# A change to a kernel

A Trainium2 kernel in raw Bass. Each change is traced through the code before it is run; then its result is given, and at the end why.

## The inputs

The reference program's inputs, by name, type and shape:

~~~text
L0_attn_x: float32 [4, 512, 128]
L0_attn_wq: float32 [1024, 128]
L0_attn_bq: float32 [1024]
L0_attn_wk: float32 [1024, 128]
L0_attn_bk: float32 [1024]
L0_attn_wv: float32 [1024, 128]
L0_attn_bv: float32 [1024]
L0_attn_wo: float32 [128, 1024]
L0_attn_bo: float32 [128]
L0_ffn_keys: float32 [16, 128]
L0_ffn_w1: float32 [16, 512, 128]
L0_ffn_b1: float32 [16, 512]
L0_ffn_w2: float32 [16, 128, 512]
L0_ffn_b2: float32 [16, 128]
L0_ffn_rw: float32 [16, 128]
L0_ffn_rb: float32 [16]
L0_c: float32 [4, 128]
L0_wmod: float32 [128, 768]
~~~

## The kernel

This version passes the check below. Parts that the changes do not touch are left out, as marked.

~~~python
import concourse.bass as bass
from concourse import mybir
from contextlib import ExitStack
B, S, E = 4, 512, 128
H, DH = 16, 64
HP = H * DH // 128
TOK = B * S
NT = TOK // 128
QT = S // 128
NX, F, TOPK = 16, 512, 4
FT = F // 128
UNITS = HP * B
WS = 16.0
SCORE_SCALE = DH ** -0.5
EPS = 1e-5
NEG = -1.0e30
FAR = 3.0e38
def adaln_block(nc, x, c_t, wmod, w_qkv, b_qk, bv_rows, wo_t, bo_rows, keys_t, rw_t, rb_row, w1_t, b1_t, w2_t, b2,
                cos_sin, causal, identity, out):
    f32, f16 = mybir.dt.float32, mybir.dt.float16
    ALU = mybir.AluOpType
    ACT = mybir.ActivationFunctionType
    AX = mybir.AxisListType
    ds = bass.ds
    with ExitStack() as ctx:
        def sb(name, shape, dt=f32):
            return ctx.enter_context(nc.sbuf_tensor(name, shape, dt))
        def sem(name):
            return ctx.enter_context(nc.semaphore(name))
        x_tok = sb("x_tok", [128, NT, E])
        big = sb("big", [128, UNITS * S])
        vo = big[:, :].rearrange("p (g b i d) -> p g b i d", g=HP, b=B, i=QT)
        w_raw = big[:, 0:3 * 1024]
        xn = big[:, UNITS * S - NT * E:UNITS * S].rearrange("p (t e) -> p t e", t=NT)
        h_f32 = sb("h_f32", [128, TOK])
        h_hi = sb("h_hi", [128, TOK], f16)
        h_lo = sb("h_lo", [128, TOK], f16)
        w_hi = sb("w_hi", [128, 3, 1024], f16)
        w_lo = sb("w_lo", [128, 3, 1024], f16)
        wo_sb = sb("wo_sb", [128, HP, E])
        ident = sb("ident", [128, 128])
        mask = sb("mask", [128, S])
        rope = sb("rope", [128, 2, S])
        bqk = sb("bqk", [128, 2, HP])
        bqk_now = sb("bqk_now", [128, 2])
        bv_b = sb("bv_b", [128, 1024])
        bo_b = sb("bo_b", [128, E])
        c_col = sb("c_col", [128, B])
        c_tmp = sb("c_tmp", [128, B])
        silu_c = sb("silu_c", [128, B])
        silu_b = sb("silu_b", [128, B, 128])
        wm = sb("wm", [128, 6, 128])
        mod_t = sb("mod_t", [128, 4, B])
        gate_a = sb("gate_a", [128, B, E])
        gate_b = sb("gate_b", [128, B, E])
        sign_t = sb("sign_t", [128, B, E])
# ... lines 57 to 70 left out
        pt_sb = [[sb(f"pt_sb{s}{a}", [128, S]) for a in range(2)] for s in range(2)]
        row_max = [sb(f"row_max{v}", [128, 2 * QT]) for v in range(2)]
        row_sum = [sb(f"row_sum{v}", [128, 2 * QT]) for v in range(2)]
        row_inv = sb("row_inv", [128, QT, 2])
        waited = sb("waited", [128, QT + 2])
        ot_t = [pt_sb[n // 2][n % 2] for n in range(4)]
        o_mid = [sb(f"o_mid{v}", [128, S]) for v in range(2)]
        h_sq = rot_c + rot_s
        k_t = sb("k_t", [128, NX])
# ... lines 80 to 97 left out
        def carve(cols, dt=f32):
            words = cols if dt == f32 else cols // 2
            ap = big[:, at[0]:at[0] + words]
            at[0] += words
            return ap if dt == f32 else ap.bitcast(dt)
# ... lines 103 to 109 left out
        weighted = [carve(S) for _ in range(2)]
        assert at[0] <= UNITS * S - NT * E
        bank = [ctx.enter_context(nc.psum_tensor(f"bank{n}", [128, 512], f32)) for n in range(8)]
        ld_x, ld_c, ld_w, ld_k, ld_b = sem("ld_x"), sem("ld_c"), sem("ld_w"), sem("ld_k"), sem("ld_b")
        consts, silu_e, silu_v, mod_mm, mod_ev = sem("consts"), sem("silu_e"), sem("silu_v"), sem("mod_mm"), sem("mod_ev")
        split_hi, split_lo = sem("split_hi"), sem("split_lo")
        dve_own = sem("dve_own")
        ln_var, ln_rstd, ln_xn, ln_tr, ln_f32, ln_hi, ln_lo = (sem(n) for n in (
            "ln_var", "ln_rstd", "ln_xn", "ln_tr", "ln_f32", "ln_hi", "ln_lo"))
        v_mm, v_ev = sem("v_mm"), sem("v_ev")
        proj_mm, raw_done, bias_here, swapped, sin_done, cos_done, rot_sum, qk_hi_done, qk_lo_done = (sem(n) for n in (
            "proj_mm", "raw_done", "bias_here", "swapped", "sin_done", "cos_done", "rot_sum", "qk_hi_done", "qk_lo_done"))
        score_mm, masked, exp_done, pt_mm, pt_a, pt_b, pv_mm, o_ev = (sem(n) for n in (
            "score_mm", "masked", "exp_done", "pt_mm", "pt_a", "pt_b", "pv_mm", "o_ev"))
        ot_mm, wo_mm, wo_ev = sem("ot_mm"), sem("wo_mm"), sem("wo_ev")
        ot_ev = [sem("ot_ev0"), sem("ot_ev1")]
        sq_done, kw_done, logit_mm, logit_ev, shifted, gexp, gates_done, gt_mm, gt_ev, b2_mm, acc_set = (
            sem(n) for n in ("sq_done", "kw_done", "logit_mm", "logit_ev", "shifted", "gexp", "gates_done",
                             "gt_mm", "gt_ev", "b2_mm", "acc_set"))
# ... lines 129 to 131 left out
            "up_mm", "gelu_done", "g_hi_a", "g_split", "down_mm", "weigh", "acc_add"))
        wx_hi_done, b1_here = sem("wx_hi_done"), sem("b1_here")
        o_ev_inv, kw_own, g_hi_v = sem("o_ev_inv"), sem("kw_own"), sem("g_hi_v")
        gate_ev, b2_ws = sem("gate_ev"), sem("b2_ws")
        fin, stored = sem("fin"), sem("stored")
        def before(hp, b, i, back):
            g = (b * QT + i) - back
            return (hp, g // QT, g % QT) if g >= 0 else (hp - 1, B + g // QT, g % QT)
        LAG = 3
        def ahead(hp, b):
            return (hp, b + 2) if b + 2 < B else (hp + 1, b + 2 - B)
        block = ctx.enter_context(nc.Block())
        @block.sync
        def _(sp):
            sp.dma_start(x_tok[:, :, :], x.rearrange("(t p) e -> p t e", p=128)).then_inc(ld_x, 16)
            sp.dma_start(ident[:, :], identity).then_inc(ld_c, 16)
            sp.dma_start(c_col[:, :], c_t).then_inc(ld_c, 16)
            sp.dma_start(wm[:, :, :], wmod.rearrange("p (m e) -> p m e", m=6)).then_inc(ld_c, 16)
            sp.dma_start(w_raw, w_qkv).then_inc(ld_w, 16)
            sp.dma_start(wo_sb[:, :, :], wo_t.rearrange("p (g e) -> p g e", g=HP)).then_inc(ld_w, 16)
            sp.dma_start(bv_b[:, :], bv_rows).then_inc(ld_b, 16)
            sp.dma_start(rope[:, :, :], cos_sin).then_inc(ld_b, 16)
            sp.dma_start(bqk[:, :, :], b_qk).then_inc(ld_b, 16)
            sp.dma_start(mask[:, :], causal).then_inc(ld_b, 16)
            sp.dma_start(bo_b[:, :], bo_rows).then_inc(ld_b, 16)
            sp.dma_start(k_t[:, :], keys_t).then_inc(ld_k, 16)
            sp.dma_start(rw_sb[:, :], rw_t).then_inc(ld_k, 16)
            sp.dma_start(rb_sb[:, :], rb_row).then_inc(ld_k, 16)
            sp.dma_start(b2_sb[:, :], b2).then_inc(ld_k, 16)
            sp.dma_start(b1_sb[:, :, :], b1_t).then_inc(ld_k, 16)
            for e in range(2):
                if e == 0:
                    sp.wait_ge(proj_mm, 2 * UNITS)
                else:
                    sp.wait_ge(ot_mm, B * HP)
                sp.dma_start(wx_raw[e][:, 0:F], w1_t[e, :, :]).then_inc(wx_ld[e], 16)
                sp.dma_start(wx_raw[e][:, F:2 * F], w2_t[e, :, :]).then_inc(wx_ld[e], 16)
            with sp.Fori(1, NX // 2) as pair:
                for e in range(2):
                    sp.wait_ge(wx_split, pair * 2 + (e - 1))
                    sp.dma_start(wx_raw[e][:, 0:F], w1_t[ds(pair * 2 + e, 1), :, :].squeeze(0)).then_inc(wx_ld[e], 16)
                    sp.dma_start(wx_raw[e][:, F:2 * F], w2_t[ds(pair * 2 + e, 1), :, :].squeeze(0)).then_inc(wx_ld[e], 16)
            for b in range(B):
                sp.wait_ge(fin, b + 1)
                sp.dma_start(out[b * S:(b + 1) * S, :].rearrange("(t p) e -> p t e", p=128),
                             acc[:, b * QT:(b + 1) * QT, :]).then_inc(stored, 16)
            sp.wait_ge(stored, 16 * B)
        @block.tensor
        def _(pe):
            mm = nc.tensor.matmul
            def three(dst, a_hi, a_lo, b_hi, b_lo, first=True, last=True):
                mm(dst, a_hi, b_hi, start=first, stop=False)
                mm(dst, a_hi, b_lo, start=False, stop=False)
                return mm(dst, a_lo, b_hi, start=False, stop=last)
            pe.wait_ge(ld_c, 48)
            pe.wait_ge(silu_v, 1)
            for n, m in enumerate((0, 1, 3, 4)):
                last = mm(bank[0][:, n * B:(n + 1) * B], wm[:, m, :], silu_c[:, :], start=True, stop=True)
            last.then_inc(mod_mm, 1)
            for n, m in enumerate((2, 5)):
                for b in range(B):
                    last = mm(bank[1 + n][:, b * E:(b + 1) * E], silu_b[:, b, :], wm[:, m, :], start=True, stop=True)
                last.then_inc(mod_mm, 1)
            def ln_transposes(ln, b):
                pe.wait_ge(ln_xn, ln * B + b + 1)
                if ln == 1 and b:
                    pe.wait_ge(ln_f32, B + b)
                for i in range(QT):
                    last = nc.tensor.transpose(bank[6 if ln else 4 + b][:, i * 128:(i + 1) * 128],
                                               xn[:, b * QT + i, :], ident[:, :])
                last.then_inc(ln_tr, 1)
            for b in range(B):
                ln_transposes(0, b)
            pe.wait_ge(ln_lo, B)
            pe.wait_ge(split_lo, 3)
            def values_in(b, first=False):
                for i in range(QT):
                    for part in range(2):
                        k = 2 * i + part
                        if not first:
                            pe.wait_ge(v_ev, b * 8 + (k - 7))
                        rows = ds(b * S + i * 128, 128)
                        cols = slice(part * 512, part * 512 + 512)
                        three(bank[k][:, :], h_hi[:, rows], h_lo[:, rows], w_hi[:, 2, cols], w_lo[:, 2, cols]).then_inc(v_mm, 1)
            pe.wait_ge(gate_ev, 2)
            values_in(0, first=True)
            with pe.Fori(1, B) as b:
                values_in(b)
            def project(hp, b, m):
                u = hp * B + b
                if m > 0 or not (isinstance(u, int) and u == 0):
                    pe.wait_ge(raw_done, u * 2 + m)
                toks = slice(b * S, (b + 1) * S)
                cols = ds(hp * 128, 128)
                three(bank[0][:, :], w_hi[:, m, cols], w_lo[:, m, cols], h_hi[:, toks], h_lo[:, toks]).then_inc(proj_mm, 1)
            def scores(hp, b, i):
                u = hp * B + b
                v = b
                if i == 0:
# ... lines 231 to 267 left out
            def group(hp, first=False, final=False):
                for b in range(B):
                    for i in range(QT):
                        scores(hp, b, i)
                        if i % 2 == 0 and not (final and b >= B - 2):
                            project(*ahead(hp, b), i // 2)
                        if i == 1 and not (first and b == 0):
                            values(*before(hp, b, i, LAG + 2))
                        if not (first and b == 0 and i < LAG):
                            transposes(*before(hp, b, i, LAG))
                        if i > 0 and not (first and b == 0):
                            values(*before(hp, b, i, LAG + 1))
            pe.wait_ge(v_ev, 2 * NT)
            for b in range(2):
                for m in range(2):
                    project(0, b, m)
            group(0, first=True)
            with pe.Fori(1, HP - 1) as hp:
                group(hp)
# ... lines 287 to 292 left out
            def out_transposes(n):
                b, hp = divmod(n, HP)
                if n >= 4:
                    pe.wait_ge(ot_ev[n % 2], (n - 4) // 2 + 1)
                for i in range(QT):
                    last = nc.tensor.transpose(bank[n % 4][:, i * 128:(i + 1) * 128], vo[:, hp, b, i, :], ident[:, :])
                last.then_inc(ot_mm, 1)
            def out_product(n):
                b, hp = divmod(n, HP)
                pe.wait_ge(ot_ev[n % 2], n // 2 + 1)
                if hp == 0 and b >= 2:
                    pe.wait_ge(wo_ev, b - 1)
                for i in range(QT):
                    toks = slice(i * 128, (i + 1) * 128)
                    last = mm(bank[4 + b % 2][:, toks], ot_t[n % 4][:, toks], wo_sb[:, hp, :],
                              start=hp == 0 and i == 0, stop=hp == HP - 1, skip_group_check=True)
                last.then_inc(wo_mm, 1)
            def logits(b):
                pe.wait_ge(kw_done, 1)
                pe.wait_ge(ln_f32, B + b + 1)
                pe.wait_ge(sq_done, b + 1)
                for t in range(b * QT, (b + 1) * QT):
# ... lines 315 to 401 left out
            down(NX - 1, 1, B - 1)
        @block.scalar
        def _(act):
            act.wait_ge(ld_c, 48)
            nc.scalar.activation(c_tmp[:, :], c_col[:, :], ACT.Exp, scale=-1.0).then_inc(silu_e, 1)
            act.wait_ge(ld_w, 32)
            for m in range(3):
                nc.scalar.activation(w_hi[:, m, :], w_raw[:, m * 1024:(m + 1) * 1024], ACT.Copy, scale=WS).then_inc(split_hi, 1)
            def ln_round(ln, b):
                act.wait_ge(ln_f32, ln * B + b + 1)
                toks = slice(b * S, (b + 1) * S)
                nc.scalar.activation(h_hi[:, toks], h_f32[:, toks], ACT.Copy).then_inc(ln_hi, 1)
            for b in range(B):
                ln_round(0, b)
            def qk_round(hp, b, m):
                act.wait_ge(rot_sum, (hp * B + b) * 2 + (m + 1))
                nc.scalar.activation(qk_hi[m][b], rot[m][:, :], ACT.Copy).then_inc(qk_hi_done, 1)
            def fetch_bias(hp):
                nc.scalar.activation(bqk_now[:, :], bqk[:, :, ds(hp, 1)].squeeze(2), ACT.Copy).then_inc(bias_here, 1)
            def unscale(hp, b, m):
                u = hp * B + b
                act.wait_ge(bias_here, hp + 1)
                if not (isinstance(u, int) and u == 0):
                    act.wait_ge(rot_sum, u * 2 + (m - 1))
                act.wait_ge(proj_mm, u * 2 + (m + 1))
                nc.scalar.activation(raw[m][:, :], bank[0][:, :], ACT.Identity, bias=bqk_now[:, m:m + 1],
                                     scale=1.0 / WS).then_inc(raw_done, 1)
# ... lines 429 to 436 left out
            def evacuate(hp, b, i):
                act.wait_ge(pt_mm, ((hp * B + b) * QT + i) * 2 + 1)
                n = (i + 1) * 128
                nc.scalar.activation(pt_sb[i % 2][0][:, 0:n], bank[2][:, 0:n], ACT.Copy).then_inc(pt_a, 1)
            def group(hp, first=False, final=False):
                for b in range(B):
                    for i in range(QT):
                        exps(hp, b, i)
                        if not (first and b == 0 and i < LAG):
                            evacuate(*before(hp, b, i, LAG))
                        if i == 0 and b == 2 and not final:
                            fetch_bias(hp + 1)
                        if i % 2 == 0 and not (final and b >= B - 2):
                            unscale(*ahead(hp, b), i // 2)
                        if i == 3 and not (final and b >= B - 2):
                            qk_round(*ahead(hp, b), 0)
                        if i == 1 and not (first and b == 0) and not (final and b == B - 1):
                            qk_round(*((hp, b + 1) if b + 1 < B else (hp + 1, 0)), 1)
            act.wait_ge(ld_b, 80)
            fetch_bias(0)
            for b in range(2):
                for m in range(2):
                    unscale(0, b, m)
                    qk_round(0, b, m)
            group(0, first=True)
            with act.Fori(1, HP - 1) as hp:
                group(hp)
# ... lines 464 to 466 left out
            def round_weights(e, w):
                act.wait_ge(wx_ld[w], (e - w) * 16 + 32)
                if not (isinstance(e, int) and e < 2):
                    act.wait_ge(down_mm, e * B - B)
                nc.scalar.activation(wx_hi[w], wx_raw[w], ACT.Copy, scale=WS).then_inc(wx_hi_done, 1)
            def gate_exp(b):
                act.wait_ge(shifted, b + 1)
                tiles = gates[:, b * QT:(b + 1) * QT, :]
                nc.scalar.activation(tiles, tiles, ACT.Exp).then_inc(gexp, 1)
            round_weights(0, 0)
            for k in range(B + 1):
                for j in range(0, HP, 2):
                    n = k * HP + j
                    if k < B:
                        act.wait_ge(ot_mm, n + 1)
                        if n >= 4:
                            act.wait_ge(wo_mm, n - 3)
                        nc.scalar.activation(ot_t[n % 4][:, :], bank[n % 4][:, :], ACT.Copy).then_inc(ot_ev[0], 1)
                    if j == 4 and k >= 2:
                        gate_exp(k - 2)
                    if j == 6 and k:
                        act.wait_ge(ln_f32, B + k)
                        nc.scalar.activation(h_sq[k - 1][:, :], h_f32[:, (k - 1) * S:k * S], ACT.Square).then_inc(sq_done, 1)
                        ln_round(1, k - 1)
# ... lines 491 to 523 left out
        def _(dve):
            own = [0]
            def step(ins):
                own[0] += 1
                ins.then_inc(dve_own, 1)
                dve.wait_ge(dve_own, own[0])
# ... lines 530 to 532 left out
            v.memset(half[:, :], -0.5).then_inc(consts, 1)
            v.memset(ws_col[:, :], WS).then_inc(consts, 1)
            v.memset(logit[:, :, NX:NX + 4], -FAR).then_inc(consts, 1)
            dve.wait_ge(silu_e, 1)
            step(v.tensor_scalar_add(c_tmp[:, :], c_tmp[:, :], 1.0))
            step(v.reciprocal(c_tmp[:, :], c_tmp[:, :]))
            step(v.tensor_tensor(silu_c[:, :], c_col[:, :], c_tmp[:, :], ALU.mult))
            v.tensor_copy(silu_b[:, :, :], silu_c[:, :].unsqueeze(2).broadcast_to([128, B, 128])).then_inc(silu_v, 1)
            def ln_statistics(ln, b):
                tiles = range(b * QT, (b + 1) * QT)
                for t in tiles:
                    v.bn_stats(stats[:, t, :], x_tok[:, t, :]).then_inc(dve_own, 1)
                own[0] += QT
                dve.wait_ge(dve_own, own[0])
                for t in tiles:
                    v.bn_aggr(mv[:, t, :], stats[:, t, :]).then_inc(dve_own, 1)
                own[0] += QT
                dve.wait_ge(dve_own, own[0])
                v.tensor_scalar_add(var_e[:, b * QT:(b + 1) * QT], mv[:, b * QT:(b + 1) * QT, 1], EPS).then_inc(ln_var, 1)
            def ln_normalise(ln, b):
                dve.wait_ge(ln_rstd, ln * B + b + 1)
                for t in range(b * QT, (b + 1) * QT):
                    last = v.tensor_scalar(xn[:, t, :], x_tok[:, t, :], mv[:, t, 0:1], rstd[:, t:t + 1],
                                           ALU.subtract, ALU.mult)
                last.then_inc(ln_xn, 1)
            def ln_modulate(ln, b):
                dve.wait_ge(ln_tr, ln * B + b + 1)
                v.tensor_scalar(h_f32[:, b * S:(b + 1) * S], bank[6 if ln else 4 + b][:, :], mod_t[:, 2 * ln + 1, b:b + 1],
                                mod_t[:, 2 * ln, b:b + 1], ALU.mult, ALU.add).then_inc(ln_f32, 1)
            def ln_low(ln, b):
                dve.wait_ge(ln_hi, ln * B + b + 1)
                toks = slice(b * S, (b + 1) * S)
                v.tensor_tensor(h_lo[:, toks], h_f32[:, toks], h_hi[:, toks], ALU.subtract).then_inc(ln_lo, 1)
            dve.wait_ge(ld_x, 16)
            for b in range(B):
                ln_statistics(0, b)
            for b in range(B):
                ln_normalise(0, b)
            dve.wait_ge(mod_mm, 1)
            v.tensor_copy(mod_t[:, :, :], bank[0][:, 0:4 * B].rearrange("p (m b) -> p m b", m=4)).then_inc(mod_ev, 1)
            dve.wait_ge(mod_ev, 1)
            v.tensor_scalar_add(mod_t[:, 1, :], mod_t[:, 1, :], 1.0).then_inc(mod_ev, 1)
            v.tensor_scalar_add(mod_t[:, 3, :], mod_t[:, 3, :], 1.0).then_inc(mod_ev, 1)
            dve.wait_ge(mod_ev, 3)
            for b in range(B):
                ln_modulate(0, b)
            for b in range(B):
                ln_low(0, b)
            for n, gate in enumerate((gate_a, gate_b)):
                dve.wait_ge(mod_mm, n + 2)
                src = bank[1 + n][:, :].rearrange("p (b e) -> p b e", b=B)
                step(v.tensor_copy(gate[:, :, :], src))
                step(v.tensor_scalar(sign_t[:, :, :], gate[:, :, :], 0.0, 2.0, ALU.is_ge, ALU.mult))
                step(v.scalar_tensor_tensor(gate[:, :, :], gate[:, :, :], -1.0, gate[:, :, :], ALU.mult, ALU.max))
                step(v.tensor_scalar_max(gate[:, :, :], gate[:, :, :], 0.25))
                v.scalar_tensor_tensor(gate[:, :, :], sign_t[:, :, :], -1.0, gate[:, :, :], ALU.add, ALU.mult).then_inc(gate_ev, 1)
            for m in range(3):
                dve.wait_ge(split_hi, m + 1)
                v.scalar_tensor_tensor(w_lo[:, m, :], w_raw[:, m * 1024:(m + 1) * 1024], WS, w_hi[:, m, :],
                                       ALU.mult, ALU.subtract).then_inc(split_lo, 1)
            dve.wait_ge(ld_b, 80)
            dve.wait_ge(split_lo, 3)
            dve.wait_ge(ln_xn, B)
            big_v = big[:, :].rearrange("p (g r) -> p g r", g=HP)
            with dve.Fori(0, B) as b:
                for i in range(QT):
                    for part in range(2):
                        dve.wait_ge(v_mm, b * 8 + (2 * i + part + 1))
                        v.scalar_tensor_tensor(
                            big_v[:, part * 4:part * 4 + 4, ds(b * S + i * 128, 128)],
                            bank[2 * i + part][:, :].rearrange("p (g d) -> p g d", g=4), 1.0 / WS,
                            bv_b[:, part * 512:part * 512 + 512].rearrange("p (g d) -> p g d", g=4),
                            ALU.mult, ALU.add).then_inc(v_ev, 1)
            neighbours = [p ^ 1 for p in range(32)]
            def rotate(hp, b, m):
                n = (hp * B + b) * 2 + m
                if not (isinstance(n, int) and n < 2):
                    dve.wait_ge(rot_sum, n - 1)
                dve.wait_ge(raw_done, n + 1)
                v.memset(waited[:, QT + m:QT + m + 1], 0.0)
                v.stream_shuffle(rot_s[m][:, :], raw[m][:, :], neighbours).then_inc(swapped, 1)
                dve.wait_ge(swapped, n + 1)
                v.tensor_tensor(rot_s[m][:, :], rot_s[m][:, :], rope[:, 1, :], ALU.mult).then_inc(sin_done, 1)
# ... lines 616 to 624 left out
            def evacuate(hp, b, i):
                dve.wait_ge(pt_mm, ((hp * B + b) * QT + i) * 2 + 2)
                n = (i + 1) * 128
                v.tensor_copy(pt_sb[i % 2][1][:, 0:n], bank[3][:, 0:n]).then_inc(pt_b, 1)
            def invert(hp, b):
                u = hp * B + b
                dve.wait_ge(exp_done, u * 8 + 8)
                v.reciprocal(row_inv[:, :, :], row_sum[b % 2][:, :].rearrange("p (i a) -> p i a", a=2)).then_inc(o_ev_inv, 1)
# ... lines 633 to 639 left out
            def group(hp, first=False, final=False):
                for b in range(B):
                    for i in range(QT):
                        if i == 0 and not (first and b < 2):
                            output(*before(hp, b, 0, 2 * QT)[:2])
                        mask_and_max(hp, b, i)
                        if i == 2 and not (first and b == 0):
                            invert(*before(hp, b, 0, QT)[:2])
                        if i % 2 == 1 and not (final and b >= B - 2):
                            rotate(*ahead(hp, b), i // 2)
                        if not (first and b == 0 and i < LAG):
                            evacuate(*before(hp, b, i, LAG))
            for b in range(2):
                for m in range(2):
                    rotate(0, b, m)
            group(0, first=True)
            with dve.Fori(1, HP - 1) as hp:
                group(hp)
# ... lines 658 to 660 left out
                evacuate(HP - 1, B - 1, i)
            invert(HP - 1, B - 1)
            output(HP - 1, B - 1)
            dve.wait_ge(ld_k, 80)
            v.scalar_tensor_tensor(k_w[:, :], k_t[:, :], 2.0, rw_sb[:, :], ALU.mult, ALU.add).then_inc(kw_own, 1)
            v.scalar_tensor_tensor(k_neg[:, :], k_t[:, :], -1.0, k_t[:, :], ALU.mult, ALU.mult).then_inc(kw_done, 1)
            v.tensor_scalar(b2_sb[:, :], b2_sb[:, :], WS, None, ALU.mult).then_inc(b2_ws, 1)
            def add_attention(b):
                dve.wait_ge(wo_mm, (b + 1) * HP)
                mid = o_mid[b % 2][:, :].rearrange("p (i e) -> p i e", i=QT)
                every = [128, QT, E]
                tiles = x_tok[:, b * QT:(b + 1) * QT, :]
                step(v.scalar_tensor_tensor(mid, bank[4 + b % 2][:, :].rearrange("p (i e) -> p i e", i=QT), 0.0,
                                            bo_b[:, :].unsqueeze(1).broadcast_to(every), ALU.add, ALU.add))
                step(v.tensor_tensor(mid, mid, gate_a[:, b, :].unsqueeze(1).broadcast_to(every), ALU.mult))
                v.tensor_tensor(tiles, tiles, mid, ALU.add).then_inc(wo_ev, 1)
                dve.wait_ge(wo_ev, b + 1)
            def choose(b):
# ... lines 679 to 696 left out
            def weights_of(b):
# ... lines 698 to 702 left out
                step(v.reciprocal(total, total))
                v.scalar_tensor_tensor(part, part, 1.0 / WS, total.unsqueeze(2).broadcast_to([128, QT, NX]),
                                       ALU.mult, ALU.mult).then_inc(gates_done, 1)
            for k in range(B + 1):
                for j in range(1, HP, 2):
                    n = k * HP + j
                    if k < B:
                        dve.wait_ge(ot_mm, n + 1)
                        if n >= 4:
                            dve.wait_ge(wo_mm, n - 3)
                        v.tensor_copy(ot_t[n % 4][:, :], bank[n % 4][:, :]).then_inc(ot_ev[1], 1)
                    if j == 1 and k:
                        add_attention(k - 1)
                        ln_statistics(1, k - 1)
# ... lines 717 to 781 left out
        def _(pool):
# ... lines 783 to 788 left out
            def rotated(hp, b, m):
# ... lines 790 to 796 left out
                if not (isinstance(n, int) and n < 2):
                    pool.wait_ge(qk_lo_done, n - 1)
                g.tensor_tensor(rot[m][:, :], rot_c[m][:, :], rot_s[m][:, :], ALU.add).then_inc(rot_sum, 1)
                pool.wait_ge(qk_hi_done, n + 1)
                g.tensor_tensor(qk_lo[m][b], rot[m][:, :], qk_hi[m][b], ALU.subtract).then_inc(qk_lo_done, 1)
            for b in range(B):
                rsqrt(0, b)
            pool.wait_ge(ld_b, 80)
            for b in range(B):
                for m in range(2):
                    rotated(0, b, m)
# ... lines 808 to 839 left out
_OUTS = [((TOK, E), 'float32')]
def kernel(**inputs):
# ... lines 842 to 844 left out
    def arr(name):
        return np.asarray(inputs[name])
    wq, wk, wv = arr("L0_attn_wq"), arr("L0_attn_wk"), arr("L0_attn_wv")
    bq, bk = arr("L0_attn_bq"), arr("L0_attn_bk")
    laid = {
        "x": arr("L0_attn_x").reshape(TOK, E),
        "c_t": arr("L0_c").T,
        "wmod": arr("L0_wmod"),
        "w_qkv": np.concatenate([w.T for w in (wq, wk, wv)], axis=1),
        "b_qk": np.stack([v.reshape(HP, 128).T for v in (bq, bk)], axis=1),
        "bv_rows": np.broadcast_to(arr("L0_attn_bv"), (128, H * DH)),
        "wo_t": arr("L0_attn_wo").T.reshape(HP, 128, E).transpose(1, 0, 2).reshape(128, HP * E),
        "bo_rows": np.broadcast_to(arr("L0_attn_bo"), (128, E)),
        "keys_t": arr("L0_ffn_keys").T,
# ... lines 859 to 876 left out
    for name, a in laid.items():
        a = np.ascontiguousarray(a)
        arrays[f"in_{name}"] = a
        aps[name] = nc.dram_tensor(f"in_{name}", a.shape, mybir.dt.from_np(a.dtype), kind="ExternalInput").ap()
    out = nc.dram_tensor("out_0", (TOK, E), mybir.dt.float32, kind="ExternalOutput").ap()
    adaln_block(nc, out=out, **aps)
# ... lines 883 to 885 left out
~~~

## The check

Each version is built for the chip and then run in the instruction-level simulator with its race detector on. The run must end, and the outputs must be finite and agree with the reference within bounds. A version can fail by a data race, a semaphore race, a deadlock, NaN or inf, wrong values, a read of memory that it has not written, or a refusal by the build. The simulator fills memory that was never written with NaN and refuses most reads of bytes that still belong to an earlier tile.

## Change 1, to the kernel above

~~~diff
--- before.py
+++ after.py
@@ -15,7 +15,7 @@
 EPS = 1e-5
 NEG = -1.0e30
 FAR = 3.0e38
-def adaln_block(nc, x, c_t, wmod, w_qkv, b_qk, bv_rows, wo_t, bo_rows, keys_t, rw_t, rb_row, w1_t, b1_t, w2_t, b2,
+def adaln_block(nc, x, c_t, wmod, w_qkv, b_qk, bv_t, wo_t, bo_rows, keys_t, rw_t, rb_row, w1_t, b1_t, w2_t, b2,
                 cos_sin, causal, identity, out):
     f32, f16 = mybir.dt.float32, mybir.dt.float16
     ALU = mybir.AluOpType
@@ -43,7 +43,10 @@
         rope = sb("rope", [128, 2, S])
         bqk = sb("bqk", [128, 2, HP])
         bqk_now = sb("bqk_now", [128, 2])
-        bv_b = sb("bv_b", [128, 1024])
+        bv_col = sb("bv_col", [128, HP])
+        bv_wide = sb("bv_wide", [128, HP, 128])
+        wo_halves = bv_wide[:, :, :].rearrange("p g e -> p (g e)").bitcast(f16)
+        wo_hi, wo_lo = (wo_halves[:, n * HP * E:(n + 1) * HP * E] for n in range(2))
         bo_b = sb("bo_b", [128, E])
         c_col = sb("c_col", [128, B])
         c_tmp = sb("c_tmp", [128, B])
@@ -73,7 +76,8 @@
         row_sum = [sb(f"row_sum{v}", [128, 2 * QT]) for v in range(2)]
         row_inv = sb("row_inv", [128, QT, 2])
         waited = sb("waited", [128, QT + 2])
-        ot_t = [pt_sb[n // 2][n % 2] for n in range(4)]
+        ot_hi = [pt_sb[n // 2][n % 2][:, :].bitcast(f16)[:, 0:S] for n in range(4)]
+        ot_lo = [pt_sb[n // 2][n % 2][:, :].bitcast(f16)[:, S:2 * S] for n in range(4)]
         o_mid = [sb(f"o_mid{v}", [128, S]) for v in range(2)]
         h_sq = rot_c + rot_s
         k_t = sb("k_t", [128, NX])
@@ -110,19 +114,24 @@
         weighted = [carve(S) for _ in range(2)]
         assert at[0] <= UNITS * S - NT * E
         bank = [ctx.enter_context(nc.psum_tensor(f"bank{n}", [128, 512], f32)) for n in range(8)]
-        ld_x, ld_c, ld_w, ld_k, ld_b = sem("ld_x"), sem("ld_c"), sem("ld_w"), sem("ld_k"), sem("ld_b")
+        ld_c, ld_wm, ld_k, ld_b = sem("ld_c"), sem("ld_wm"), sem("ld_k"), sem("ld_b")
         consts, silu_e, silu_v, mod_mm, mod_ev = sem("consts"), sem("silu_e"), sem("silu_v"), sem("mod_mm"), sem("mod_ev")
         split_hi, split_lo = sem("split_hi"), sem("split_lo")
         dve_own = sem("dve_own")
         ln_var, ln_rstd, ln_xn, ln_tr, ln_f32, ln_hi, ln_lo = (sem(n) for n in (
             "ln_var", "ln_rstd", "ln_xn", "ln_tr", "ln_f32", "ln_hi", "ln_lo"))
-        v_mm, v_ev = sem("v_mm"), sem("v_ev")
+        ld_x = [sem(f"ld_x{b}") for b in range(B)]
+        v_mm, v_ev_a, v_ev_v = sem("v_mm"), sem("v_ev_a"), sem("v_ev_v")
+        ld_wv, ld_wqk, ld_wo, ld_bv = sem("ld_wv"), sem("ld_wqk"), sem("ld_wo"), sem("ld_bv")
+        bv_here, bvwo_mm, bo_done, wo_hi_done, wo_lo_done = (sem(n) for n in (
+            "bv_here", "bvwo_mm", "bo_done", "wo_hi_done", "wo_lo_done"))
+        gate_here = sem("gate_here")
         proj_mm, raw_done, bias_here, swapped, sin_done, cos_done, rot_sum, qk_hi_done, qk_lo_done = (sem(n) for n in (
             "proj_mm", "raw_done", "bias_here", "swapped", "sin_done", "cos_done", "rot_sum", "qk_hi_done", "qk_lo_done"))
         score_mm, masked, exp_done, pt_mm, pt_a, pt_b, pv_mm, o_ev = (sem(n) for n in (
             "score_mm", "masked", "exp_done", "pt_mm", "pt_a", "pt_b", "pv_mm", "o_ev"))
         ot_mm, wo_mm, wo_ev = sem("ot_mm"), sem("wo_mm"), sem("wo_ev")
-        ot_ev = [sem("ot_ev0"), sem("ot_ev1")]
+        ot_hi_done, ot_lo_done = sem("ot_hi_done"), sem("ot_lo_done")
         sq_done, kw_done, logit_mm, logit_ev, shifted, gexp, gates_done, gt_mm, gt_ev, b2_mm, acc_set = (
             sem(n) for n in ("sq_done", "kw_done", "logit_mm", "logit_ev", "shifted", "gexp", "gates_done",
                              "gt_mm", "gt_ev", "b2_mm", "acc_set"))
@@ -132,7 +141,7 @@
             "up_mm", "gelu_done", "g_hi_a", "g_split", "down_mm", "weigh", "acc_add"))
         wx_hi_done, b1_here = sem("wx_hi_done"), sem("b1_here")
         o_ev_inv, kw_own, g_hi_v = sem("o_ev_inv"), sem("kw_own"), sem("g_hi_v")
-        gate_ev, b2_ws = sem("gate_ev"), sem("b2_ws")
+        b2_ws = sem("b2_ws")
         fin, stored = sem("fin"), sem("stored")
         def before(hp, b, i, back):
             g = (b * QT + i) - back
@@ -143,17 +152,21 @@
         block = ctx.enter_context(nc.Block())
         @block.sync
         def _(sp):
-            sp.dma_start(x_tok[:, :, :], x.rearrange("(t p) e -> p t e", p=128)).then_inc(ld_x, 16)
-            sp.dma_start(ident[:, :], identity).then_inc(ld_c, 16)
             sp.dma_start(c_col[:, :], c_t).then_inc(ld_c, 16)
-            sp.dma_start(wm[:, :, :], wmod.rearrange("p (m e) -> p m e", m=6)).then_inc(ld_c, 16)
-            sp.dma_start(w_raw, w_qkv).then_inc(ld_w, 16)
-            sp.dma_start(wo_sb[:, :, :], wo_t.rearrange("p (g e) -> p g e", g=HP)).then_inc(ld_w, 16)
-            sp.dma_start(bv_b[:, :], bv_rows).then_inc(ld_b, 16)
+            for b in range(B):
+                sp.dma_start(x_tok[:, b * QT:(b + 1) * QT, :],
+                             x[b * S:(b + 1) * S, :].rearrange("(t p) e -> p t e", p=128)).then_inc(ld_x[b], 16)
+                if b == 0:
+                    sp.dma_start(ident[:, :], identity).then_inc(ld_wm, 16)
+                    sp.dma_start(wm[:, :, :], wmod.rearrange("p (m e) -> p m e", m=6)).then_inc(ld_wm, 16)
+            sp.dma_start(w_raw[:, 2048:3072], w_qkv[:, 2048:3072]).then_inc(ld_wv, 16)
+            sp.dma_start(bv_col[:, :], bv_t).then_inc(ld_bv, 16)
+            sp.dma_start(bo_b[:, :], bo_rows).then_inc(ld_bv, 16)
+            sp.dma_start(wo_sb[:, :, :], wo_t.rearrange("p (g e) -> p g e", g=HP)).then_inc(ld_wo, 16)
+            sp.dma_start(w_raw[:, 0:2048], w_qkv[:, 0:2048]).then_inc(ld_wqk, 16)
             sp.dma_start(rope[:, :, :], cos_sin).then_inc(ld_b, 16)
             sp.dma_start(bqk[:, :, :], b_qk).then_inc(ld_b, 16)
             sp.dma_start(mask[:, :], causal).then_inc(ld_b, 16)
-            sp.dma_start(bo_b[:, :], bo_rows).then_inc(ld_b, 16)
             sp.dma_start(k_t[:, :], keys_t).then_inc(ld_k, 16)
             sp.dma_start(rw_sb[:, :], rw_t).then_inc(ld_k, 16)
             sp.dma_start(rb_sb[:, :], rb_row).then_inc(ld_k, 16)
@@ -183,7 +196,7 @@
                 mm(dst, a_hi, b_hi, start=first, stop=False)
                 mm(dst, a_hi, b_lo, start=False, stop=False)
                 return mm(dst, a_lo, b_hi, start=False, stop=last)
-            pe.wait_ge(ld_c, 48)
+            pe.wait_ge(ld_wm, 32)
             pe.wait_ge(silu_v, 1)
             for n, m in enumerate((0, 1, 3, 4)):
                 last = mm(bank[0][:, n * B:(n + 1) * B], wm[:, m, :], silu_c[:, :], start=True, stop=True)
@@ -202,21 +215,11 @@
                 last.then_inc(ln_tr, 1)
             for b in range(B):
                 ln_transposes(0, b)
-            pe.wait_ge(ln_lo, B)
-            pe.wait_ge(split_lo, 3)
-            def values_in(b, first=False):
-                for i in range(QT):
-                    for part in range(2):
-                        k = 2 * i + part
-                        if not first:
-                            pe.wait_ge(v_ev, b * 8 + (k - 7))
-                        rows = ds(b * S + i * 128, 128)
-                        cols = slice(part * 512, part * 512 + 512)
-                        three(bank[k][:, :], h_hi[:, rows], h_lo[:, rows], w_hi[:, 2, cols], w_lo[:, 2, cols]).then_inc(v_mm, 1)
-            pe.wait_ge(gate_ev, 2)
-            values_in(0, first=True)
-            with pe.Fori(1, B) as b:
-                values_in(b)
+            pe.wait_ge(bv_here, 1)
+            pe.wait_ge(ld_wo, 16)
+            for hp in range(HP):
+                last = mm(bank[3][:, 0:E], bv_wide[:, hp, :], wo_sb[:, hp, :], start=hp == 0, stop=hp == HP - 1)
+            last.then_inc(bvwo_mm, 1)
             def project(hp, b, m):
                 u = hp * B + b
                 if m > 0 or not (isinstance(u, int) and u == 0):
@@ -224,6 +227,30 @@
                 toks = slice(b * S, (b + 1) * S)
                 cols = ds(hp * 128, 128)
                 three(bank[0][:, :], w_hi[:, m, cols], w_lo[:, m, cols], h_hi[:, toks], h_lo[:, toks]).then_inc(proj_mm, 1)
+            pe.wait_ge(split_lo, 1)
+            for b in range(B):
+                pe.wait_ge(ln_lo, b + 1)
+                for k in range(8):
+                    i, part = k // 2, k % 2
+                    if b:
+                        pe.wait_ge((v_ev_a, v_ev_v)[part], (b - 1) * QT + i + 1)
+                        if k == 0:
+                            pe.wait_ge(raw_done, b)
+                    elif k == 0:
+                        pe.wait_ge(mod_ev, 1)
+                    elif k <= 2:
+                        pe.wait_ge(gate_here, k)
+                    elif k == 3:
+                        pe.wait_ge(bo_done, 1)
+                    else:
+                        pe.wait_ge(ln_f32, k - 3)
+                    rows = slice(b * S + i * 128, b * S + (i + 1) * 128)
+                    cols = slice(part * 512, part * 512 + 512)
+                    three(bank[k][:, :], h_hi[:, rows], h_lo[:, rows], w_hi[:, 2, cols], w_lo[:, 2, cols]).then_inc(v_mm, 1)
+                    if k == 3:
+                        pe.wait_ge(split_lo, 3)
+                        pe.wait_ge(v_ev_a, b * QT + 1)
+                        project(0, b // 2, b % 2)
             def scores(hp, b, i):
                 u = hp * B + b
                 v = b
@@ -277,10 +304,8 @@
                             transposes(*before(hp, b, i, LAG))
                         if i > 0 and not (first and b == 0):
                             values(*before(hp, b, i, LAG + 1))
-            pe.wait_ge(v_ev, 2 * NT)
-            for b in range(2):
-                for m in range(2):
-                    project(0, b, m)
+            pe.wait_ge(v_ev_a, NT)
+            pe.wait_ge(v_ev_v, NT)
             group(0, first=True)
             with pe.Fori(1, HP - 1) as hp:
                 group(hp)
@@ -293,19 +318,23 @@
             def out_transposes(n):
                 b, hp = divmod(n, HP)
                 if n >= 4:
-                    pe.wait_ge(ot_ev[n % 2], (n - 4) // 2 + 1)
+                    pe.wait_ge(ot_lo_done, n - 3)
                 for i in range(QT):
                     last = nc.tensor.transpose(bank[n % 4][:, i * 128:(i + 1) * 128], vo[:, hp, b, i, :], ident[:, :])
                 last.then_inc(ot_mm, 1)
             def out_product(n):
                 b, hp = divmod(n, HP)
-                pe.wait_ge(ot_ev[n % 2], n // 2 + 1)
+                pe.wait_ge(wo_lo_done, 1)
+                pe.wait_ge(ot_lo_done, n + 1)
                 if hp == 0 and b >= 2:
                     pe.wait_ge(wo_ev, b - 1)
                 for i in range(QT):
                     toks = slice(i * 128, (i + 1) * 128)
-                    last = mm(bank[4 + b % 2][:, toks], ot_t[n % 4][:, toks], wo_sb[:, hp, :],
-                              start=hp == 0 and i == 0, stop=hp == HP - 1, skip_group_check=True)
+                    cols = slice(hp * E, (hp + 1) * E)
+                    parts = ((ot_hi, wo_hi), (ot_hi, wo_lo), (ot_lo, wo_hi))
+                    for k, (o_part, w_part) in enumerate(parts):
+                        last = mm(bank[4 + b % 2][:, toks], o_part[n % 4][:, toks], w_part[:, cols],
+                                  start=hp == 0 and i == 0 and k == 0, stop=hp == HP - 1 and k == 2, skip_group_check=True)
                 last.then_inc(wo_mm, 1)
             def logits(b):
                 pe.wait_ge(kw_done, 1)
@@ -402,16 +431,23 @@
             down(NX - 1, 1, B - 1)
         @block.scalar
         def _(act):
-            act.wait_ge(ld_c, 48)
+            act.wait_ge(ld_c, 16)
             nc.scalar.activation(c_tmp[:, :], c_col[:, :], ACT.Exp, scale=-1.0).then_inc(silu_e, 1)
-            act.wait_ge(ld_w, 32)
-            for m in range(3):
-                nc.scalar.activation(w_hi[:, m, :], w_raw[:, m * 1024:(m + 1) * 1024], ACT.Copy, scale=WS).then_inc(split_hi, 1)
+            act.wait_ge(ld_wv, 16)
+            nc.scalar.activation(w_hi[:, 2, :], w_raw[:, 2048:3072], ACT.Copy, scale=WS).then_inc(split_hi, 1)
+            for n, gate in enumerate((gate_a, gate_b)):
+                act.wait_ge(mod_mm, n + 2)
+                nc.scalar.activation(gate[:, :, :], bank[1 + n][:, :].rearrange("p (b e) -> p b e", b=B),
+                                     ACT.Copy).then_inc(gate_here, 1)
             def ln_round(ln, b):
                 act.wait_ge(ln_f32, ln * B + b + 1)
                 toks = slice(b * S, (b + 1) * S)
                 nc.scalar.activation(h_hi[:, toks], h_f32[:, toks], ACT.Copy).then_inc(ln_hi, 1)
-            for b in range(B):
+            ln_round(0, 0)
+            act.wait_ge(ld_wqk, 16)
+            for m in range(2):
+                nc.scalar.activation(w_hi[:, m, :], w_raw[:, m * 1024:(m + 1) * 1024], ACT.Copy, scale=WS).then_inc(split_hi, 1)
+            for b in range(1, B):
                 ln_round(0, b)
             def qk_round(hp, b, m):
                 act.wait_ge(rot_sum, (hp * B + b) * 2 + (m + 1))
@@ -450,14 +486,24 @@
                             unscale(*ahead(hp, b), i // 2)
                         if i == 3 and not (final and b >= B - 2):
                             qk_round(*ahead(hp, b), 0)
-                        if i == 1 and not (first and b == 0) and not (final and b == B - 1):
+                        if i == 1 and not (final and b == B - 1):
                             qk_round(*((hp, b + 1) if b + 1 < B else (hp + 1, 0)), 1)
-            act.wait_ge(ld_b, 80)
+            act.wait_ge(ld_b, 48)
             fetch_bias(0)
-            for b in range(2):
-                for m in range(2):
-                    unscale(0, b, m)
-                    qk_round(0, b, m)
+            act.wait_ge(bvwo_mm, 1)
+            nc.scalar.activation(wo_hi, wo_sb[:, :, :].rearrange("p g e -> p (g e)"), ACT.Copy, scale=WS).then_inc(wo_hi_done, 1)
+            big_v = big[:, :].rearrange("p (g r) -> p g r", g=HP)
+            for b in range(B):
+                for i in range(QT):
+                    act.wait_ge(split_lo, 3)
+                    act.wait_ge(v_mm, b * 8 + 2 * i + 1)
+                    nc.scalar.activation(big_v[:, 0:4, b * S + i * 128:b * S + (i + 1) * 128],
+                                         bank[2 * i][:, :].rearrange("p (g d) -> p g d", g=4), ACT.Copy,
+                                         scale=1.0 / WS).then_inc(v_ev_a, 1)
+                    if i == 1:
+                        unscale(0, b // 2, b % 2)
+                        if b:
+                            qk_round(0, (b - 1) // 2, (b - 1) % 2)
             group(0, first=True)
             with act.Fori(1, HP - 1) as hp:
                 group(hp)
@@ -475,13 +521,13 @@
                 nc.scalar.activation(tiles, tiles, ACT.Exp).then_inc(gexp, 1)
             round_weights(0, 0)
             for k in range(B + 1):
-                for j in range(0, HP, 2):
+                for j in range(HP):
                     n = k * HP + j
                     if k < B:
                         act.wait_ge(ot_mm, n + 1)
                         if n >= 4:
                             act.wait_ge(wo_mm, n - 3)
-                        nc.scalar.activation(ot_t[n % 4][:, :], bank[n % 4][:, :], ACT.Copy).then_inc(ot_ev[0], 1)
+                        nc.scalar.activation(ot_hi[n % 4], bank[n % 4][:, :], ACT.Copy).then_inc(ot_hi_done, 1)
                     if j == 4 and k >= 2:
                         gate_exp(k - 2)
                     if j == 6 and k:
@@ -533,6 +579,7 @@
             v.memset(half[:, :], -0.5).then_inc(consts, 1)
             v.memset(ws_col[:, :], WS).then_inc(consts, 1)
             v.memset(logit[:, :, NX:NX + 4], -FAR).then_inc(consts, 1)
+            dve.wait_ge(ld_c, 16)
             dve.wait_ge(silu_e, 1)
             step(v.tensor_scalar_add(c_tmp[:, :], c_tmp[:, :], 1.0))
             step(v.reciprocal(c_tmp[:, :], c_tmp[:, :]))
@@ -563,46 +610,38 @@
                 dve.wait_ge(ln_hi, ln * B + b + 1)
                 toks = slice(b * S, (b + 1) * S)
                 v.tensor_tensor(h_lo[:, toks], h_f32[:, toks], h_hi[:, toks], ALU.subtract).then_inc(ln_lo, 1)
-            dve.wait_ge(ld_x, 16)
-            for b in range(B):
+            def weights_low(m):
+                n = (m + 1) % 3
+                dve.wait_ge(split_hi, n + 1)
+                v.scalar_tensor_tensor(w_lo[:, m, :], w_raw[:, m * 1024:(m + 1) * 1024], WS, w_hi[:, m, :],
+                                       ALU.mult, ALU.subtract).then_inc(split_lo, 1)
+            for b in range(B):
+                dve.wait_ge(ld_x[b], 16)
                 ln_statistics(0, b)
-            for b in range(B):
-                ln_normalise(0, b)
+                if b:
+                    ln_normalise(0, b - 1)
+            ln_normalise(0, B - 1)
+            dve.wait_ge(ld_bv, 32)
+            v.tensor_copy(bv_wide[:, :, :], bv_col[:, :].unsqueeze(2).broadcast_to([128, HP, 128])).then_inc(bv_here, 1)
             dve.wait_ge(mod_mm, 1)
             v.tensor_copy(mod_t[:, :, :], bank[0][:, 0:4 * B].rearrange("p (m b) -> p m b", m=4)).then_inc(mod_ev, 1)
             dve.wait_ge(mod_ev, 1)
             v.tensor_scalar_add(mod_t[:, 1, :], mod_t[:, 1, :], 1.0).then_inc(mod_ev, 1)
             v.tensor_scalar_add(mod_t[:, 3, :], mod_t[:, 3, :], 1.0).then_inc(mod_ev, 1)
             dve.wait_ge(mod_ev, 3)
-            for b in range(B):
+            ln_modulate(0, 0)
+            weights_low(2)
+            ln_low(0, 0)
+            dve.wait_ge(bvwo_mm, 1)
+            v.tensor_tensor(bo_b[:, :], bank[3][:, 0:E], bo_b[:, :], ALU.add).then_inc(bo_done, 1)
+            for b in range(1, B):
                 ln_modulate(0, b)
-            for b in range(B):
+            weights_low(0)
+            weights_low(1)
+            for b in range(1, B):
                 ln_low(0, b)
-            for n, gate in enumerate((gate_a, gate_b)):
-                dve.wait_ge(mod_mm, n + 2)
-                src = bank[1 + n][:, :].rearrange("p (b e) -> p b e", b=B)
-                step(v.tensor_copy(gate[:, :, :], src))
-                step(v.tensor_scalar(sign_t[:, :, :], gate[:, :, :], 0.0, 2.0, ALU.is_ge, ALU.mult))
-                step(v.scalar_tensor_tensor(gate[:, :, :], gate[:, :, :], -1.0, gate[:, :, :], ALU.mult, ALU.max))
-                step(v.tensor_scalar_max(gate[:, :, :], gate[:, :, :], 0.25))
-                v.scalar_tensor_tensor(gate[:, :, :], sign_t[:, :, :], -1.0, gate[:, :, :], ALU.add, ALU.mult).then_inc(gate_ev, 1)
-            for m in range(3):
-                dve.wait_ge(split_hi, m + 1)
-                v.scalar_tensor_tensor(w_lo[:, m, :], w_raw[:, m * 1024:(m + 1) * 1024], WS, w_hi[:, m, :],
-                                       ALU.mult, ALU.subtract).then_inc(split_lo, 1)
-            dve.wait_ge(ld_b, 80)
             dve.wait_ge(split_lo, 3)
-            dve.wait_ge(ln_xn, B)
-            big_v = big[:, :].rearrange("p (g r) -> p g r", g=HP)
-            with dve.Fori(0, B) as b:
-                for i in range(QT):
-                    for part in range(2):
-                        dve.wait_ge(v_mm, b * 8 + (2 * i + part + 1))
-                        v.scalar_tensor_tensor(
-                            big_v[:, part * 4:part * 4 + 4, ds(b * S + i * 128, 128)],
-                            bank[2 * i + part][:, :].rearrange("p (g d) -> p g d", g=4), 1.0 / WS,
-                            bv_b[:, part * 512:part * 512 + 512].rearrange("p (g d) -> p g d", g=4),
-                            ALU.mult, ALU.add).then_inc(v_ev, 1)
+            dve.wait_ge(ln_tr, B)
             neighbours = [p ^ 1 for p in range(32)]
             def rotate(hp, b, m):
                 n = (hp * B + b) * 2 + m
@@ -649,9 +688,15 @@
                             rotate(*ahead(hp, b), i // 2)
                         if not (first and b == 0 and i < LAG):
                             evacuate(*before(hp, b, i, LAG))
-            for b in range(2):
-                for m in range(2):
-                    rotate(0, b, m)
+            big_v = big[:, :].rearrange("p (g r) -> p g r", g=HP)
+            for b in range(B):
+                for i in range(QT):
+                    dve.wait_ge(v_mm, b * 8 + 2 * i + 2)
+                    v.tensor_scalar(big_v[:, 4:8, b * S + i * 128:b * S + (i + 1) * 128],
+                                    bank[2 * i + 1][:, :].rearrange("p (g d) -> p g d", g=4), 1.0 / WS, None,
+                                    ALU.mult).then_inc(v_ev_v, 1)
+                    if i == 2:
+                        rotate(0, b // 2, b % 2)
             group(0, first=True)
             with dve.Fori(1, HP - 1) as hp:
                 group(hp)
@@ -661,6 +706,9 @@
                 evacuate(HP - 1, B - 1, i)
             invert(HP - 1, B - 1)
             output(HP - 1, B - 1)
+            dve.wait_ge(wo_hi_done, 1)
+            v.scalar_tensor_tensor(wo_lo, wo_sb[:, :, :].rearrange("p g e -> p (g e)"), WS, wo_hi,
+                                   ALU.mult, ALU.subtract).then_inc(wo_lo_done, 1)
             dve.wait_ge(ld_k, 80)
             v.scalar_tensor_tensor(k_w[:, :], k_t[:, :], 2.0, rw_sb[:, :], ALU.mult, ALU.add).then_inc(kw_own, 1)
             v.scalar_tensor_tensor(k_neg[:, :], k_t[:, :], -1.0, k_t[:, :], ALU.mult, ALU.mult).then_inc(kw_done, 1)
@@ -670,8 +718,8 @@
                 mid = o_mid[b % 2][:, :].rearrange("p (i e) -> p i e", i=QT)
                 every = [128, QT, E]
                 tiles = x_tok[:, b * QT:(b + 1) * QT, :]
-                step(v.scalar_tensor_tensor(mid, bank[4 + b % 2][:, :].rearrange("p (i e) -> p i e", i=QT), 0.0,
-                                            bo_b[:, :].unsqueeze(1).broadcast_to(every), ALU.add, ALU.add))
+                step(v.scalar_tensor_tensor(mid, bank[4 + b % 2][:, :].rearrange("p (i e) -> p i e", i=QT),
+                                            1.0 / WS, bo_b[:, :].unsqueeze(1).broadcast_to(every), ALU.mult, ALU.add))
                 step(v.tensor_tensor(mid, mid, gate_a[:, b, :].unsqueeze(1).broadcast_to(every), ALU.mult))
                 v.tensor_tensor(tiles, tiles, mid, ALU.add).then_inc(wo_ev, 1)
                 dve.wait_ge(wo_ev, b + 1)
@@ -703,14 +751,20 @@
                 step(v.reciprocal(total, total))
                 v.scalar_tensor_tensor(part, part, 1.0 / WS, total.unsqueeze(2).broadcast_to([128, QT, NX]),
                                        ALU.mult, ALU.mult).then_inc(gates_done, 1)
+            for n, gate in enumerate((gate_a, gate_b)):
+                step(v.tensor_scalar(sign_t[:, :, :], gate[:, :, :], 0.0, 2.0, ALU.is_ge, ALU.mult))
+                step(v.scalar_tensor_tensor(gate[:, :, :], gate[:, :, :], -1.0, gate[:, :, :], ALU.mult, ALU.max))
+                step(v.tensor_scalar_max(gate[:, :, :], gate[:, :, :], 0.25))
+                step(v.scalar_tensor_tensor(gate[:, :, :], sign_t[:, :, :], -1.0, gate[:, :, :], ALU.add, ALU.mult))
             for k in range(B + 1):
-                for j in range(1, HP, 2):
+                for j in range(HP):
                     n = k * HP + j
                     if k < B:
                         dve.wait_ge(ot_mm, n + 1)
                         if n >= 4:
                             dve.wait_ge(wo_mm, n - 3)
-                        v.tensor_copy(ot_t[n % 4][:, :], bank[n % 4][:, :]).then_inc(ot_ev[1], 1)
+                        dve.wait_ge(ot_hi_done, n + 1)
+                        v.tensor_tensor(ot_lo[n % 4], bank[n % 4][:, :], ot_hi[n % 4], ALU.subtract).then_inc(ot_lo_done, 1)
                     if j == 1 and k:
                         add_attention(k - 1)
                         ln_statistics(1, k - 1)
@@ -801,7 +855,7 @@
                 g.tensor_tensor(qk_lo[m][b], rot[m][:, :], qk_hi[m][b], ALU.subtract).then_inc(qk_lo_done, 1)
             for b in range(B):
                 rsqrt(0, b)
-            pool.wait_ge(ld_b, 80)
+            pool.wait_ge(ld_b, 48)
             for b in range(B):
                 for m in range(2):
                     rotated(0, b, m)
@@ -852,7 +906,7 @@
         "wmod": arr("L0_wmod"),
         "w_qkv": np.concatenate([w.T for w in (wq, wk, wv)], axis=1),
         "b_qk": np.stack([v.reshape(HP, 128).T for v in (bq, bk)], axis=1),
-        "bv_rows": np.broadcast_to(arr("L0_attn_bv"), (128, H * DH)),
+        "bv_t": arr("L0_attn_bv").reshape(HP, 128).T,
         "wo_t": arr("L0_attn_wo").T.reshape(HP, 128, E).transpose(1, 0, 2).reshape(128, HP * E),
         "bo_rows": np.broadcast_to(arr("L0_attn_bo"), (128, E)),
         "keys_t": arr("L0_ffn_keys").T,
~~~

### Trace

1. Hunks in order.
- The argument `bv_rows` becomes `bv_t`. `bv_b` (1024 words) goes; `bv_col` (8) and `bv_wide` (1024) come, with f16 views `wo_hi` and `wo_lo` over `bv_wide`.
- `ot_t` becomes `ot_hi`/`ot_lo`, f16 halves of the four `pt_sb` tiles.
- Semaphores: `ld_x` becomes four; `ld_w` splits into `ld_wv`, `ld_wqk`, `ld_wo`; `v_ev` into `v_ev_a`/`v_ev_v`; `ot_ev` into `ot_hi_done`/`ot_lo_done`. `gate_ev` goes.
- SP: loads reordered and split.
- PE: bias product into bank 3; value products unrolled, with four projections into bank 0 among them; output product in three f16 parts.
- ACT: `w_hi` order 2, 0, 1; gate copies; `wo_hi`; even-bank value copies; `unscale`/`qk_round` interleaved; all eight `ot_hi` per k.
- DVE: `weights_low`, normalise interleaved with statistics, `bo_b` update, odd-bank copies, `wo_lo`, gate arithmetic moved late, `ot_lo` for every n.
- Pool waits `ld_b` 48; the host lays out `bv_t`.

2. Loads. `ld_c` has one DMA (16), `ld_wm` two (32), `ld_bv` two (32), `ld_b` three (48), and `ld_x[b]`, `ld_wv`, `ld_wqk`, `ld_wo` one each (16). Every printed wait asks for the whole count. The Trainium skill's DMA page says only the full 16 per DMA means the data landed, and full totals satisfy that. DVE lost its own `ld_b` wait, yet `rotate` reads `rope` and `mask_and_max` needs `mask`. `rotate` waits `raw_done`, and ACT issues `unscale` only after `act.wait_ge(ld_b, 48)`. That chain closes both reads.

3. DVE prologue. Statistics of b=0, then b=1 followed by normalise 0, and so on; normalise b waits `ln_rstd` b+1, which follows `ln_var` b+1 already issued. `weights_low(2)` waits `split_hi` 1, (0) waits 2, (1) waits 3; ACT writes m=2, 0, 1. The counts match the slices. ACT blocks at `ln_round(0, 0)` on `ln_f32` 1, issued before `weights_low(2)`. The later rounds follow `w_hi` 0 and 1, while DVE modulates 1..3 before asking for them. No cycle.

4. Bias fold. `bv_t` is [128, 8], element [p, g] = bv[g*128+p]; `wo_sb[:, g, :]` holds the same 128 rows. Each `bv_wide[:, hp, :]` is K=128 by M=128, so every output partition receives the whole bv·Wo in 128 columns of bank 3. Softmax weights sum to one, so adding this to `bo_b` replaces the bias on V. `bo_b` is written in place by DVE and read much later by DVE: is that ordered by completion? PE waits `bo_done` at k=3 before `v_mm` 4, and DVE waits `v_mm` 4. Ordered.

5. Does `wo_hi` overwrite `bv_wide` while PE reads it? ACT has `act.wait_ge(bvwo_mm, 1)` on the last of the eight matmuls, and matmuls complete in order. `bv_wide` is 1024 words, 2048 f16: `wo_hi` takes 0:1024, `wo_lo` 1024:2048. DVE waits `wo_hi_done`, PE waits `wo_lo_done`. Closed.

6. PSUM for value products, b=0. Bank 0 waits `mod_ev` 1 (DVE copy done), banks 1 and 2 wait `gate_here` 1 and 2, bank 3 `bo_done`, and banks 4..7 `ln_f32` 1..4, matching transposes into 4+b. After k=3, PE waits `split_lo` 3 and `v_ev_a` 1, so bank 0 is drained before `project(0,0,0)`. At b=1, k=0 waits `v_ev_a` 1 and `raw_done` 1. At b=3, k=7 waits `v_ev_v` 12; the projection waits `v_ev_a` 13 and `raw_done` 3. Each bank's last reader is waited for.

7. Can ACT, DVE, Pool and PE lock here?
- b=0: ACT copies i=0, i=1, then `unscale` waits `proj_mm` 1, which needs `v_ev_a` 1, already given. DVE at i=2 rotates n=0 on `raw_done` 1.
- b=1: `unscale` n=1, then `qk_round` n=0 on `rot_sum` 1, which DVE's b=0 rotation feeds.
- b=3: `unscale` n=3 waits `rot_sum` 2, `qk_round` n=2 waits `rot_sum` 3. Pool at n=2 needs `qk_lo_done` 1 and has it.
- Group 0: `unscale` n=4 waits `rot_sum` 3. At i=1 `qk_round` n=3 waits `rot_sum` 4, fed by DVE's rotation at b=3, i=2. That is why `not (first and b == 0)` was removed; n=3 is rounded exactly once. At i=3 comes n=4. The order stays 0,1,2,3,4.
No cycle appears.

8. Aliasing in `big`. Each g has 2048 words. ACT writes g 0..3 (columns 0:8192), covering `w_raw` 0:3072. Its `split_lo` 3 wait follows all `w_lo` reads, and those follow all `w_hi` reads. DVE writes g 4..7; g=7 is columns 14336:16384, exactly `xn`. `dve.wait_ge(ln_tr, B)` ensures PE has read all of it. Before group 0 PE waits both counts to NT=16, and each engine gives 4×4=16.

9. Gates. ACT writes `gate_a` and `gate_b`; DVE has no direct `gate_here` wait. PE's waits at k=1 and k=2 precede `v_mm` 2 and 3, and DVE waits later `v_mm` values, so the moved arithmetic reads finished copies. Each of its instructions is a `step`, so same-engine reads are ordered too. `own` stays a straight Python count.

10. Output product. ACT waits `ot_mm` n+1 and, from n=4, `wo_mm` n-3, then writes `ot_hi[n%4]`. DVE waits `ot_hi_done` n+1 before reading the same bank, so no two engines read one bank together. PE reuses the bank at `ot_lo_done` n-3, covering both readers. For n=0: f16 columns 0:512 and 512:1024 of `pt_sb[0][0]` are disjoint. One SBUF and one PSUM input is legal on DVE. The sole start per b is hp=0, i=0, k=0; it clears the bank's bits, parts k=1,2 add, and i=1 first overwrites and then adds. The 16 in the weights is removed by `1.0 / WS`.

11. New coupling: every `ot_lo` needs ACT and every `out_product` needs DVE, where each once served alternate n. ACT at j=6 waits `ln_f32` B+k; if DVE modulated at j=7, it would first wait `ot_hi_done` for j=7 and both would stop. Equally, `gate_exp` at j=4 needs `shifted` before DVE's j=5. Printed DVE code has `add_attention` at j=1; the places of modulate and `choose`, and PE's interleaving, are left out. Nothing printed makes the cycle. It remains the residual doubt.

12. Space grows by 8 words per partition, 32 bytes; the total cannot be formed. Left out at least partly are, among others, `scores`, `values`, `transposes`, `exps`, `mask_and_max`, `output`, `rotated`, `rsqrt`, `choose`, `weights_of` and `kernel`.

13. Weighing. The riskiest new access is the value copy over live `w_raw` and `xn`, closed by ACT's `act.wait_ge(split_lo, 3)` and `dve.wait_ge(ln_tr, B)`. Bank 0 sharing is closed by `v_ev_a` and `raw_done`. No printed line yields a fault; a deadlock in the partly unseen output loop is the leading alternative. The forecast is a pass.

Verdict before the run: it passes the check (chance of passing: 75 in 100).

### Result

The version passed the check.

## Why change 1 passed

A near version failed with a semaphore race:

~~~text
SemaphoreRace: DVE (I-5482) waits for semaphore $100 ld_x >= 16, which can be met by SP (I-53) (incremented it to 16) and also by SP (I-58) (incremented it to 64): on hardware the wait may pass after either.
~~~

From that version to this one:

~~~diff
--- before.py
+++ after.py
@@ -115,5 +115,5 @@
         assert at[0] <= UNITS * S - NT * E
         bank = [ctx.enter_context(nc.psum_tensor(f"bank{n}", [128, 512], f32)) for n in range(8)]
-        ld_x, ld_c, ld_wm, ld_k, ld_b = sem("ld_x"), sem("ld_c"), sem("ld_wm"), sem("ld_k"), sem("ld_b")
+        ld_c, ld_wm, ld_k, ld_b = sem("ld_c"), sem("ld_wm"), sem("ld_k"), sem("ld_b")
         consts, silu_e, silu_v, mod_mm, mod_ev = sem("consts"), sem("silu_e"), sem("silu_v"), sem("mod_mm"), sem("mod_ev")
         split_hi, split_lo = sem("split_hi"), sem("split_lo")
@@ -121,4 +121,5 @@
         ln_var, ln_rstd, ln_xn, ln_tr, ln_f32, ln_hi, ln_lo = (sem(n) for n in (
             "ln_var", "ln_rstd", "ln_xn", "ln_tr", "ln_f32", "ln_hi", "ln_lo"))
+        ld_x = [sem(f"ld_x{b}") for b in range(B)]
         v_mm, v_ev_a, v_ev_v = sem("v_mm"), sem("v_ev_a"), sem("v_ev_v")
         ld_wv, ld_wqk, ld_wo, ld_bv = sem("ld_wv"), sem("ld_wqk"), sem("ld_wo"), sem("ld_bv")
@@ -155,5 +156,5 @@
             for b in range(B):
                 sp.dma_start(x_tok[:, b * QT:(b + 1) * QT, :],
-                             x[b * S:(b + 1) * S, :].rearrange("(t p) e -> p t e", p=128)).then_inc(ld_x, 16)
+                             x[b * S:(b + 1) * S, :].rearrange("(t p) e -> p t e", p=128)).then_inc(ld_x[b], 16)
                 if b == 0:
                     sp.dma_start(ident[:, :], identity).then_inc(ld_wm, 16)
@@ -616,5 +617,5 @@
                                        ALU.mult, ALU.subtract).then_inc(split_lo, 1)
             for b in range(B):
-                dve.wait_ge(ld_x, 16 * (b + 1))
+                dve.wait_ge(ld_x[b], 16)
                 ln_statistics(0, b)
                 if b:
~~~

The place most easily broken is the split load of `x_tok`. One DMA and one wait of 16 became four DMAs, and `ln_statistics(0, b)` starts after its own part. This version gives each part `ld_x[b]`, raised by one DMA to 16, and DVE waits `dve.wait_ge(ld_x[b], 16)`, so only the DMA that fills tiles `b * QT:(b + 1) * QT` can meet that wait.

The near version raised a single `ld_x` by 16 in all four DMAs and waited `16 * (b + 1)`. Its message says the wait for 16 can be met by SP (I-53), which brought it to 16, or by SP (I-58), which brought it to 64. These are likely the `b == 0` and `b == 3` loads; the message names no tile. No wait orders the increments of the four loads.

The rule comes from the message and from the Trainium skill's page on DMA: a DMA's 16 is up to 16 separate engine increments, and two DMAs in flight on one semaphore can fill each other's count before the first has landed. A total over all DMAs, such as `ld_wm` at 32 or `ld_b` at 48, has no such ambiguity. The earlier passing kernel was protected by having one DMA on `ld_x`. Behaviour on the chip was not run.

The trace in hindsight. The forecast was right. Step 2 decided it: `ld_x[b]` has one DMA and a wait of 16, and shared load semaphores are awaited at their full totals. Recounted: `v_ev_v` 12 and `v_ev_a` 13 at b=3, `raw_done` 3, `xn` at columns 14336:16384, growth of 32 bytes. Step 2 did not single out the split of `x_tok` as the main risk; step 13 ranked the copies over `w_raw` and `xn` above it. The pass settles step 11's doubt about a lock in the partly unseen output loop, for the simulator only. Step 11 rested on the left-out places of modulate and `choose`.

To carry over. When one load is split into several DMAs that are consumed part by part, check that each partial wait is on a semaphore that only its own DMA raises, or that every increment it does not count is ordered after the wait or after the increments it counts. A semaphore shared by DMAs in flight without such an order is sound only for a wait on their full total.
